# A change to a kernel

A Trainium2 kernel in raw Bass. Each change is traced through the code before it is run; then its result is given, and at the end why.

## The inputs

From the reference program:

~~~python
kernel_name = 'mk_sandwich_d1_jaxref_r8_db61d0'
~~~

The reference program's inputs, by name, type and shape:

~~~text
L0_attn_x: float32 [16, 256, 128]
L0_attn_ln1_g: float32 [2, 128]
L0_attn_ln1_b: float32 [2, 128]
L0_attn_wq: float32 [2, 128, 128]
L0_attn_bq: float32 [2, 128]
L0_attn_wk: float32 [2, 128, 128]
L0_attn_bk: float32 [2, 128]
L0_attn_wv: float32 [2, 128, 128]
L0_attn_bv: float32 [2, 128]
L0_attn_wo: float32 [2, 128, 128]
L0_attn_bo: float32 [2, 128]
L0_attn_ln2_g: float32 [2, 128]
L0_attn_ln2_b: float32 [2, 128]
L0_attn_w1: float32 [2, 128, 512]
L0_attn_b1: float32 [2, 512]
L0_attn_w2: float32 [2, 512, 128]
L0_attn_b2: float32 [2, 128]
L0_attn_lnf_g: float32 [128]
L0_attn_lnf_b: float32 [128]
L0_ffn_w_router: float32 [128, 32]
L0_ffn_w_gate: float32 [32, 128, 128]
L0_ffn_w_up: float32 [32, 128, 128]
L0_ffn_w_down: float32 [32, 128, 128]
~~~

## The kernel

This version passes the check below. Parts that the changes do not touch are left out, as marked.

~~~python
from contextlib import ExitStack
import numpy as np
import concourse.bass as bass
from concourse import mybir
F32 = mybir.dt.float32
BF16 = mybir.dt.bfloat16
U32 = mybir.dt.uint32
ALU = mybir.AluOpType
ACT = mybir.ActivationFunctionType
AX = mybir.AxisListType
P = 128
NB, T = 16, 256
H, HD = 16, 8
L = 2
FF = 512
NCH = FF // P
E, CAP = 32, 160
NT = NB * T // P
HALF = CAP // 2
# ... lines 20 to 24 left out
ROW_PROD = 64
ROW_ALL = 112
ROW_MAX = 113
# ... lines 28 to 34 stand in the diff
    krows = np.zeros((P, T), np.float32)
    for j in range(N_MASK):
        qrows[ROW_MASK + j, [3 * j, P + 1 + 3 * j]] = 1.0
        krows[ROW_MASK + j] = np.where(q < P, np.where(q > 3 * j, BIG, 0.0), np.where(q > P + 1 + 3 * j, BIG, 0.0))
    qrows[ROW_ALL] = (q % 3 == 0) & (q < P)
    krows[ROW_ALL] = np.where(q >= P, BIG, 0.0)
    krows[ROW_MAX:ROW_MAX + 3] = 1.0
# ... lines 42 to 49 stand in the diff
def item_at(n):
    if n < 0 or n > 2 * NB + 3 or n in (1, 3, 2 * NB, 2 * NB + 2):
# ... lines 52 to 54 left out
class Step:
    def __init__(self, s=None, i=None, c=0):
        def at(d):
            if i is None:
                return item_at(s + d)
# ... lines 60 to 73 stand in the diff
        _build(nc, ctx, ins, out)
def _build(nc, ctx, ins, out):
    def sb(name, shape, dt=F32):
        return ctx.enter_context(nc.sbuf_tensor(name, shape, dt))
# ... lines 78 to 80 left out
    def sem(name):
        if name not in sems:
            sems[name] = ctx.enter_context(nc.semaphore(name))
# ... lines 84 to 96 stand in the diff
    XR = sb("x_inner", [P, NT * P])
    qst = [sb(f"q_stack{p}", [P, H, T], BF16) for p in range(2)]
    kst = [sb(f"k_stack{p}", [P, H, T], BF16) for p in range(2)]
    vpad = [sb(f"v_pad{p}", [P, 2, H, 32]) for p in range(2)]
    probs = sb("probs", [P, 8, 2 * T])
    hn = sb("hn", [P, 2, P])
    hT = sb("hT", [P, T])
    qk32 = sb("qk32", [P, 2 * T])
    rest = sb("rest", [P, 2 * T])
    parts = sb("parts", [P, 3, 2 * T], BF16)
# ... lines 107 to 110 left out
    yraw = sb("yraw", [P, 2 * T])
    rden = sb("rden", [P, 2 * H])
    yn = sb("yn", [P, 2 * H, HD])
    yT = sb("yT", [P, T])
# ... lines 115 to 120 stand in the diff
    rs = {k: sb(f"rs_{k}", [P, 2, 2]) for k in bn}
    consts = {k: sb(f"c_{k}", [P, v.shape[1]]) for k, v in constants().items()}
    ident = consts["ident"]
# ... lines 124 to 127 left out
    wq = [sb(f"wq{l}", [P, P]) for l in range(L)]
    wk = [sb(f"wk{l}", [P, P]) for l in range(L)]
    wv = [sb(f"wv{l}", [P, P]) for l in range(L)]
# ... lines 131 to 143 stand in the diff
    logits = sb("logits", [P, NT * E])
# ... lines 145 to 161 left out
    sm_ps = [ps(f"sm_ps{i}", [P, 2, T]) for i in range(2)]
    pv_ps = ps("pv_ps", [P, 2 * T])
    mt_ps = ps("mt_ps", [P, 2, 512], BF16)
    ma_ps = ps("ma_ps", [P, 512])
    mb_ps = ps("mb_ps", [P, 512])
    block = ctx.enter_context(nc.Block())
    def x_of(buf, b):
        if isinstance(b, int):
            return buf[:, b * 2 * P:(b + 1) * 2 * P]
        return buf[:, bass.ds(b * (2 * P), 2 * P)]
    def tiles(ap):
        return ap.rearrange("p (t c) -> p t c", t=2)
    def tile_of(buf, b, t):
        if isinstance(b, int):
# ... lines 176 to 189 stand in the diff
        buf = (qst[0], qst[1], kst[0], kst[1])[q]
        return buf[0:HALF, :, :].rearrange("p h t -> p (h t)").bitcast(F32).rearrange("p (n c) -> p n c", c=P)
    def sync_tail(sp):
        sp.wait_ge(sem("scattered"), 16 * NT)
        for q in range(4):
            rows = xbuf_d[q * 8 * CAP:(q + 1) * 8 * CAP, :].rearrange("(n p) c -> p n c", p=HALF)
            sp.dma_start(expert_rows(q), rows).then_inc(sem(f"buf_in{q}"), 16)
        for e in range(E):
            sp.wait_ge(sem("y_out"), e + 1)
            rows = ybuf_d[e * CAP:(e + 1) * CAP, :].rearrange("(n p) c -> p n c", p=HALF)
# ... lines 200 to 209 left out
        pool.wait_ge(sem("xt"), NB)
# ... lines 211 to 273 left out
        link(dve.tensor_reduce(small["rev"][:, :], cd, AX.X, ALU.max))
        dve.tensor_tensor(oh, cd, wide(small["rev"][:, :]), ALU.is_equal).then_inc(sem("onehot"), 1)
# ... lines 276 to 279 left out
        for m, bank in enumerate((ma_ps, mb_ps)):
# ... lines 281 to 287 left out
        for m, bank in enumerate(sm_ps):
# ... lines 289 to 300 left out
        link(dve.tensor_tensor(small["to"][:, :], small["slot"][:, :], consts["dump"][:, :], ALU.subtract))
        link(dve.tensor_tensor(small["to"][:, :], small["to"][:, :], small["taken"][:, :], ALU.mult))
        link(dve.tensor_tensor(slot_in[:, :], small["to"][:, :], consts["dump"][:, :], ALU.add))
# ... lines 304 to 340 left out
        pe.wait_ge(sem("xt"), NB)
        pe.wait_ge(sem("exp"), 16 * 2 * NB)
        pe.wait_ge(sem("maxed"), 16 * 2 * NB)
        pe.wait_ge(sem("ffn_out"), 2 * NB)
# ... lines 345 to 355 left out
                pe.wait_ge(sem("gelu"), 4 * 2 * NB)
# ... lines 357 to 367 left out
        for m, bank in enumerate((ma_ps, mb_ps)):
# ... lines 369 to 402 left out
    def _(sp):
        xv = ins["L0_attn_x"].rearrange("b (t p) c -> p (b t) c", p=P)
        xo = XO[:, :].rearrange("p (n c) -> p n c", c=P)
        sp.dma_start(xo[:, 0:2, :], xv[:, 0:2, :]).then_inc(sem("x_first"), 16)
# ... lines 407 to 438 stand in the diff
            sp.dma_start(w[:, :, :], ins["L0_ffn_w_" + name].rearrange("e h f -> h e f")).then_inc(sem("experts_in"), 16)
        sp.wait_ge(sem("zeroed"), 1)
# ... lines 441 to 443 left out
        sp.dma_start(ybuf_d[DUMP:DUMP + P, :], zero[:, 0:P]).then_inc(sem("dram_zero"), 16)
# ... lines 445 to 460 stand in the diff
                         nm_rows[:, g, :]).then_inc(sem(f"max_in{g}"), 16)
        def step(w, _):
            if w.next is not None:
                read_stack(w.next, 1)
            if w.cur is not None:
                max_rows(w.cur, 1)
# ... lines 467 to 479 stand in the diff
                read_stack(w.proj, 0)
        run_steps(sp, step)
        sync_tail(sp)
    @block.gpsimd
    def _(pool):
# ... lines 485 to 495 left out
        pool.wait_ge(sem("scratch"), 1)
        def rstd(key, o, count):
            pool.wait_ge(sem(f"mv_{key}"), count)
            pool.tensor_tensor(rs[key][:, :, 0:1], mv[key][:, :, 1:2], eps_mh[:, :, 0:1], ALU.add).then_inc(sem(f"ve_{key}"), 1)
            pool.wait_ge(sem(f"ve_{key}"), o + 1)
            pool.tensor_tensor(rs[key][:, :, 1:2], rs[key][:, :, 0:1], eps_mh[:, :, 1:2], ALU.pow).then_inc(sem(f"rs_{key}"), 1)
        def normalize(key, o, count, dst, src, done):
            rstd(key, o, count)
            pool.tensor_tensor(dst, src, mv[key][:, :, 0:1].to_broadcast([P, 2, P]), ALU.subtract).then_inc(sem(f"sub_{key}"), 1)
            pool.wait_ge(sem(f"sub_{key}"), o + 1)
            pool.wait_ge(sem(f"rs_{key}"), o + 1)
# ... lines 507 to 521 stand in the diff
                pool.wait_ge(sem("f1_norm"), f + 1)
                pool.tensor_tensor(fin[:, :, :], fin[:, :, :], lnf[:, 0:1, :].to_broadcast([P, 2, P]), ALU.mult).then_inc(sem("f1_g"), 1)
                pool.wait_ge(sem("f1_g"), f + 1)
                pool.tensor_tensor(fin[:, :, :], fin[:, :, :], lnf[:, 1:2, :].to_broadcast([P, 2, P]), ALU.add).then_inc(sem("f1_b"), 1)
            if w.proj is not None:
                o = w.proj.o
                pool.wait_ge(sem("qk32"), o + 1)
# ... lines 529 to 535 stand in the diff
                normalize("f2", f, 2 * f + 2, fin[:, :, :], fin[:, :, :], "f2_norm")
# ... lines 537 to 554 stand in the diff
    def _(dve):
        dve.wait_ge(sem("setup_in"), 16 * N_LOADS)
        dve.tensor_copy(identb[:, :], ident[:, :]).then_inc(sem("dve_const"), 1)
        dve.tensor_copy(trib[:, :], consts["tri"][:, :]).then_inc(sem("dve_const"), 1)
        dve.memset(onesb[:, :], 1.0).then_inc(sem("dve_const"), 1)
        dve.memset(scratch[:, :], 0.0).then_inc(sem("scratch"), 1)
# ... lines 561 to 567 stand in the diff
                    last = dve.tensor_copy(buf[p][0:ROWS, h:h + 4, :],
                                           consts[key][0:ROWS, :].rearrange("p (o t) -> p o t", o=1).to_broadcast([ROWS, 4, T]))
        last.then_inc(sem("stack_const"), 1)
        for l in range(L):
# ... lines 572 to 577 stand in the diff
                src = buf[:, t, :] if b is None else tile_of(buf, b, t)
                dve.bn_stats(bn[key][:, t, :], src).then_inc(sem(f"bn_{key}"), 1)
        def aggregate(key, o):
            dve.wait_ge(sem(f"bn_{key}"), 2 * o + 2)
            hold(dve, o)
            for t in range(2):
                dve.bn_aggr(mv[key][:, t, :], bn[key][:, t, :]).then_inc(sem(f"mv_{key}"), 1)
# ... lines 585 to 587 left out
            dve.wait_ge(sem("maxed"), 16 * item.o + 8 * g + 8)
# ... lines 589 to 599 left out
        def minus_max_rows(item, g):
            c = 2 * item.o + g
            dve.wait_ge(sem("nm_mm"), c + 1)
            if due(16 * item.o):
                dve.wait_ge(sem(f"max_in{g}"), 16 * item.o)
            dve.tensor_copy(nm_rows[:, g, :], mt_ps[0:48, g, 0:P]).then_inc(sem("nm_rows"), 1)
        def step(w, _):
            for j in range(H):
                if w.next is not None:
                    o = w.next.o
                    dve.wait_ge(sem("sm_mm"), 16 * o + j + 1)
# ... lines 611 to 631 stand in the diff
                    src = ma_ps[:, :].rearrange("p (n r) -> p n r", r=32)
                    dve.reciprocal(rden[:, :].rearrange("p (n u) -> p n u", u=2), src[:, :, 16:18]).then_inc(sem("rden"), 1)
                    dve.wait_ge(sem("rden"), a.o + 1)
                    if due(a.o):
                        dve.wait_ge(sem("ynt_mm"), a.o)
                    dve.tensor_tensor(yn[:, :, :].rearrange("p (n u) d -> p n u d", u=2),
# ... lines 638 to 692 stand in the diff
    def _(act):
        def step(w, _):
            for j in range(H):
# ... lines 696 to 707 left out
                    act.activation(yraw[:, :], pv_ps[:, :], ACT.Copy).then_inc(sem("yraw"), 1)
                if j == 1 and w.next is not None:
# ... lines 710 to 714 left out
                    for u in range(2):
                        dst = vpad[c.p][:, :, :, :].rearrange("p t (n u) c -> p t n u c", u=2)[:, :, :, u, 8 * u:8 * u + HD]
# ... lines 717 to 764 stand in the diff
    @block.tensor
    def _(pe):
        pe.wait_ge(sem("setup_in"), 16 * N_LOADS)
# ... lines 768 to 775 stand in the diff
                b = a if masked else 1 - a
                x, y = (kst, qst) if transposed else (qst, kst)
                last = pe.matmul(bank[:, a, b * P:(b + 1) * P], x[item.p][rows, h, a * P:(a + 1) * P],
                                 y[item.p][rows, h, b * P:(b + 1) * P], start=True, stop=True)
            return last
        def weigh(item, q):
            pe.wait_ge(sem("exp"), 16 * item.o + 4 * q + 4)
            if q == 0:
                if due(item.o):
                    pe.wait_ge(sem("yraw"), item.o)
# ... lines 786 to 792 stand in the diff
                                     start=(u == 0 and t == 0), stop=(u == 1 and t == 1),
                                     tile_position=(0, 32 * g), skip_group_check=True)
            last.then_inc(sem("pv_mm"), 1)
        def turn_maxima(item, g):
            c = 2 * item.o + g
            pe.wait_ge(sem("nm_parts"), c + 1)
            if due(c):
# ... lines 800 to 812 stand in the diff
                        pe.wait_ge(sem("v_in"), k.o + 1)
# ... lines 814 to 862 stand in the diff
                        last = pe.transpose(mb_ps[:, t * P:(t + 1) * P], hn[:, t, :], ident[:, :])
# ... lines 864 to 873 stand in the diff
                        last = pe.transpose(ma_ps[:, m * P:(m + 1) * P], yraw[:, n * P:(n + 1) * P], ident[:, :])
                    last.then_inc(sem("yt_mm"), 1)
                if j == 4 and w.proj is not None:
                    c = w.proj
                    pe.wait_ge(sem("hT"), c.o + 1)
                    for side, wt in enumerate((wq, wk)):
                        last = pe.matmul(mb_ps[:, side * T:(side + 1) * T], wt[c.l][:, :], hT[:, :], start=True, stop=True)
# ... lines 881 to 927 stand in the diff
                                 "w1", "b1", "w2", "b2", "lnf_g", "lnf_b")]
# ... lines 929 to 943 left out
~~~

## The check

Each version is built for the chip and then run in the instruction-level simulator with its race detector on. The run must end, and the outputs must be finite and agree with the reference within bounds. A version can fail by a data race, a semaphore race, a deadlock, NaN or inf, wrong values, a read of memory that it has not written, or a refusal by the build. The simulator fills memory that was never written with NaN and refuses most reads of bytes that still belong to an earlier tile.

## Change 1, to the kernel above

~~~diff
--- before.py
+++ after.py
@@ -28,7 +28,7 @@
 ROWS = 116
 BLOCKS = [(0, 0), (0, 1), (0, 2), (1, 0), (1, 1), (2, 0)]
 DUMP = E * CAP
-FIRST_LOOP, LAST_LOOP = 3, 13
+FIRST_LOOP, LAST_LOOP = 4, 13
 def constants():
     q = np.arange(T)
     qrows = np.zeros((P, T), np.float32)
@@ -42,8 +42,10 @@
     ident = np.eye(P, dtype=np.float32)
     tri = np.triu(np.ones((P, P), np.float32))
     rev = np.tile(E - np.arange(E, dtype=np.float32), (P, 1))
+    order = np.arange(P).reshape(2, 2, 4, HD).transpose(0, 2, 1, 3).reshape(-1)
+    perm = np.eye(P, dtype=np.float32)[:, order]
     dump = DUMP + np.arange(NT, dtype=np.float32)[None, :] * P + np.arange(P, dtype=np.float32)[:, None]
-    return {"qrows": qrows, "krows": krows, "ident": ident, "tri": tri, "rev": rev, "dump": dump}
+    return {"qrows": qrows, "krows": krows, "ident": ident, "tri": tri, "rev": rev, "dump": dump, "perm": perm}
 class Item:
     def __init__(self, n, o, b, layer, parity):
         self.n, self.o, self.b, self.l, self.p = n, o, b, layer, parity
@@ -60,14 +62,17 @@
             k = c + d
             b = i + k // 2 if k % 2 == 0 else i + (k - 5) // 2
             return Item(None, 2 * i + (k - 2), b, k % 2, k % 2)
+        self.pre = at(3)
+        self.raw = self.pre if self.pre is not None and self.pre.l == 0 else None
+        self.proj = at(2)
+        self.next = at(1)
         self.cur = at(0)
-        self.next = at(1)
-        self.proj = at(2)
-        raw = at(4)
-        self.raw = raw if raw is not None and raw.l == 0 else None
         self.post = at(-1)
         self.last = at(-2)
-        self.final = self.last if self.last is not None and self.last.l == 1 else None
+        self.old = at(-3)
+        old, oldest = self.old, at(-4)
+        self.final = old if old is not None and old.l == 1 else None
+        self.router = oldest if oldest is not None and oldest.l == 1 else None
 def build(nc, ins, out):
     ctx = ExitStack()
     with ctx:
@@ -84,13 +89,16 @@
         return sems[name]
     def due(value):
         return not isinstance(value, int) or value > 0
+    n_holds = [0]
     def hold(eng, value):
         if value is not None and not isinstance(value, int):
+            n_holds[0] += 1
+            to = scratch[:, n_holds[0]:n_holds[0] + 1]
             if eng is nc.vector:
-                eng.tensor_copy(scratch[:, 0:1], scratch[:, 1:2])
+                eng.tensor_copy(to, scratch[:, 0:1])
             else:
-                eng.tensor_tensor(scratch[:, 2:3], scratch[:, 3:4], scratch[:, 4:5], ALU.add)
-    parts_d = [nc.dram_tensor(f"parts_d{p}", (2, 3, HD, H, T), BF16, kind="Internal").ap() for p in range(2)]
+                eng.tensor_tensor(to, scratch[:, 0:1], scratch[:, 0:1], ALU.add)
+    parts_d = [nc.dram_tensor(f"parts_d{p}", (3, 2, HD, H, T), BF16, kind="Internal").ap() for p in range(2)]
     xbuf_d = nc.dram_tensor("xbuf_d", (DUMP + NB * T, P), F32, kind="Internal").ap()
     ybuf_d = nc.dram_tensor("ybuf_d", (DUMP + P, P), F32, kind="Internal").ap()
     XO = sb("x_outer", [P, NT * P])
@@ -115,6 +123,7 @@
     hn2 = sb("hn2", [P, 2, P])
     h2T = sb("h2T", [P, T])
     gel = sb("gel", [P, NCH, T])
+    w_in = gel[:, :, :].rearrange("p k t -> p (k t)").rearrange("p (n c) -> p n c", c=P)
     fin = sb("fin", [P, 2, P])
     bn = {k: sb(f"bn_{k}", [P, 2, 6]) for k in ("raw", "proj", "post", "f1", "f2", "f3")}
     mv = {k: sb(f"mv_{k}", [P, 2, 2]) for k in bn}
@@ -131,13 +140,13 @@
     wo = [sb(f"wo{l}", [P, P]) for l in range(L)]
     w1 = [sb(f"w1{l}", [P, FF]) for l in range(L)]
     w2 = [sb(f"w2{l}", [P, NCH, P]) for l in range(L)]
-    cols = [sb(f"cols{l}", [P, 7 + NCH]) for l in range(L)]
+    cols = sb("cols", [P, 7 + NCH, L])
     bo_row = [sb(f"bo_row{l}", [P, 2, P]) for l in range(L)]
     b2_row = [sb(f"b2_row{l}", [P, 2, P]) for l in range(L)]
     lnf = sb("lnf", [P, 2, P])
     wr = sb("wr", [P, E])
     zero = sb("zero", [P, 512])
-    scratch = sb("scratch", [P, 5])
+    scratch = sb("scratch", [P, 64])
     wgate = sb("wgate", [P, E, P])
     wup = sb("wup", [P, E, P])
     wdown = sb("wdown", [P, E, P])
@@ -176,14 +185,14 @@
             return buf[:, (2 * b + t) * P:(2 * b + t + 1) * P]
         return buf[:, bass.ds(b * (2 * P) + t * P, P)]
     def run_steps(eng, step):
-        for s in range(-4, 2 * FIRST_LOOP):
+        for s in range(-3, 2 * FIRST_LOOP):
             step(Step(s), None)
         with eng.Fori(FIRST_LOOP, LAST_LOOP + 1) as i:
             for c in range(2):
                 step(Step(i=i, c=c), (i, c))
-        for s in range(2 * LAST_LOOP + 2, 2 * NB + 6):
+        for s in range(2 * LAST_LOOP + 2, 2 * NB + 8):
             step(Step(s), None)
-    N_LOADS = 6 + L * (4 + 48 + 6 + NCH + 4) + 3
+    N_LOADS = len(consts) + L * (6 + 2 + 1 + 4) + 5 + 3
     def xt_tile(n):
         return XR[:, n * P:(n + 1) * P]
     def expert_rows(q):
@@ -407,32 +416,26 @@
         loads = []
         for k in consts:
             loads.append((consts[k][:, :], ins["const_" + k]))
+        for n, name in ((0, "ln1_g"), (1, "ln1_b"), (4, "ln2_g"), (5, "ln2_b"), (6, "bv")):
+            loads.append((cols[:, n, :].rearrange("p (l o) -> p l o", o=1), ins["L0_attn_" + name].rearrange("l (p o) -> p l o", o=1)))
         for l in range(L):
-            col = lambda name: ins["L0_attn_" + name][l].rearrange("(p o) -> p o", o=1)
             row = lambda name: ins["L0_attn_" + name][l:l + 1, :].to_broadcast([P, P])
-            loads += [(wq[l][:, :], ins["L0_attn_wq"][l]), (wk[l][:, :], ins["L0_attn_wk"][l]),
-                      (w1[l][:, :], ins["L0_attn_w1"][l]),
-                      (w2[l][:, :, :], ins["L0_attn_w2"][l].rearrange("(k p) n -> p k n", p=P))]
-            for s in range(2):
-                for u in range(2):
-                    for g in range(4):
-                        a = 64 * s + 16 * g + 8 * u
-                        c = 64 * s + 32 * u + 8 * g
-                        loads.append((wv[l][:, a:a + HD], ins["L0_attn_wv"][l][:, c:c + HD]))
-                        loads.append((wo[l][a:a + HD, :], ins["L0_attn_wo"][l][c:c + HD, :]))
-                        loads.append((cols[l][a:a + HD, 6:7], col("bv")[c:c + HD, :]))
-            for n, name in enumerate(("ln1_g", "ln1_b", "bq", "bk", "ln2_g", "ln2_b")):
-                loads.append((cols[l][:, n:n + 1], col(name)))
-            for c in range(NCH):
-                loads.append((cols[l][:, 7 + c:8 + c], ins["L0_attn_b1"][l, c * P:(c + 1) * P].rearrange("(p o) -> p o", o=1)))
+            for n, name in ((2, "bq"), (3, "bk")):
+                loads.append((cols[:, n, l:l + 1], ins["L0_attn_" + name][l].rearrange("(h d o) -> d h o", h=H, o=1)))
+            for n, name in enumerate(("wq", "wk", "wv", "wo")):
+                loads.append((w_in[:, 4 * l + n, :], ins["L0_attn_" + name][l]))
+            loads += [(w1[l][:, :], ins["L0_attn_w1"][l]),
+                      (w2[l][:, :, :], ins["L0_attn_w2"][l].rearrange("(k p) n -> p k n", p=P)),
+                      (cols[:, 7:7 + NCH, l:l + 1], ins["L0_attn_b1"][l].rearrange("(k p o) -> p k o", p=P, o=1))]
             for t in range(2):
                 loads.append((bo_row[l][:, t, :], row("bo")))
                 loads.append((b2_row[l][:, t, :], row("b2")))
         loads.append((lnf[:, 0, :], ins["L0_attn_lnf_g"].rearrange("(o c) -> o c", o=1).to_broadcast([P, P])))
         loads.append((lnf[:, 1, :], ins["L0_attn_lnf_b"].rearrange("(o c) -> o c", o=1).to_broadcast([P, P])))
         loads.append((wr[:, :], ins["L0_ffn_w_router"]))
-        for dst, src in loads:
-            sp.dma_start(dst, src).then_inc(sem("setup_in"), 16)
+        with nc.allow_non_contiguous_dma(reason="a vector goes to one element a partition"):
+            for dst, src in loads:
+                sp.dma_start(dst, src).then_inc(sem("setup_in"), 16)
         assert len(loads) == N_LOADS, len(loads)
         sp.dma_start(xo[:, 2:, :], xv[:, 2:, :]).then_inc(sem("x_rest"), 16)
         for w, name in ((wgate, "gate"), (wup, "up"), (wdown, "down")):
@@ -445,16 +448,17 @@
         def read_stack(item, g):
             hs = slice(8 * g, 8 * g + 8)
             d = parts_d[item.p]
-            if due(16 * item.o - 32 + 8 * g + 8):
+            sp.wait_ge(sem("stack_const"), 1)
+            if g == 0:
+                sp.wait_ge(sem("parts_out"), 16 * item.o + 16)
+            if (g == 1 or isinstance(item.o, int)) and due(16 * item.o - 32 + 8 * g + 8):
                 sp.wait_ge(sem("st_mm"), 16 * item.o - 32 + 8 * g + 8)
-            sp.wait_ge(sem("stack_const"), 1)
-            sp.wait_ge(sem("parts_out"), 96 * item.o + 96)
-            for n, (a, _) in enumerate(BLOCKS):
-                sp.dma_start(qst[item.p][ROW_PROD + 8 * n:ROW_PROD + 8 * n + 8, hs, :],
-                             d[0, a][:, hs, :]).then_inc(sem(f"stack_in{g}"), 16)
-            for n, m in ((0, 3), (3, 2), (5, 1)):
-                sp.dma_start(kst[item.p][ROW_PROD + 8 * n:ROW_PROD + 8 * (n + m), hs, :],
-                             d[1, 0:m].rearrange("a d h t -> (a d) h t")[:, hs, :]).then_inc(sem(f"stack_in{g}"), 16)
+            for n, m, a in ((0, 3, 0), (3, 2, 1), (5, 1, 2)):
+                rows = slice(ROW_PROD + 8 * n, ROW_PROD + 8 * (n + m))
+                q = d[a, 0:1][:, :, hs, :].rearrange("n d h t -> n d (h t)")
+                sp.dma_start(qst[item.p][rows, hs, :], q.to_broadcast([m, HD, 8 * T])).then_inc(sem(f"stack_in{g}"), 16)
+                k = d[0:m, 1][:, :, hs, :].rearrange("n d h t -> n d (h t)")
+                sp.dma_start(kst[item.p][rows, hs, :], k).then_inc(sem(f"stack_in{g}"), 16)
         def max_rows(item, g):
             sp.wait_ge(sem("nm_rows"), 2 * item.o + g + 1)
             sp.dma_start(qst[item.p][ROW_MAX:ROW_MAX + 3, 8 * g:8 * g + 8, :],
@@ -467,13 +471,11 @@
             if w.proj is not None:
                 c = w.proj
                 if isinstance(c.o, int):
-                    if due(144 * (c.o - 1)):
-                        sp.wait_ge(sem("stack_in1"), 144 * (c.o - 1))
+                    if due(96 * (c.o - 1)):
+                        sp.wait_ge(sem("stack_in1"), 96 * (c.o - 1))
                 sp.wait_ge(sem("parts"), c.o + 1)
-                for a in range(3):
-                    for side in range(2):
-                        sp.dma_start(parts_d[c.p][side, a].rearrange("d h t -> h d t"),
-                                     parts[:, a, side * T:(side + 1) * T]).then_inc(sem("parts_out"), 16)
+                sp.dma_start(parts_d[c.p].rearrange("a s d h t -> (d h) (a s) t"),
+                             parts[:, :, :].rearrange("p a (s t) -> p (a s) t", s=2)).then_inc(sem("parts_out"), 16)
             if w.next is not None:
                 max_rows(w.next, 0)
             if w.proj is not None:
@@ -507,15 +509,9 @@
             hold(pool, o)
             pool.tensor_tensor(dst, dst, rs[key][:, :, 1:2].to_broadcast([P, 2, P]), ALU.mult).then_inc(sem(done), 1)
         def step(w, _):
-            if w.proj is not None:
-                o = w.proj.o
-                if due(o):
-                    pool.wait_ge(sem("hn_mm"), o)
-                normalize("proj", o, 2 * o + 2, hn[:, :, :], tiles(x_of(XR, w.proj.b)), "hn")
-            if w.post is not None:
-                a = w.post
-                pool.wait_ge(sem("setup_bo"), L)
-                pool.tensor_tensor(tiles(x_of(XR, a.b)), tiles(x_of(XR, a.b)), bo_row[a.l][:, :, :], ALU.add).then_inc(sem("bo_add"), 1)
+            if w.router is not None:
+                f = w.router.b
+                normalize("f3", f, 2 * f + 2, tiles(x_of(XR, f)), tiles(x_of(XO, f)), "xt")
             if w.final is not None:
                 f = w.final.b
                 normalize("f1", f, 2 * f + 2, fin[:, :, :], tiles(x_of(XR, f)), "f1_norm")
@@ -529,7 +525,12 @@
                 if due(o):
                     pool.wait_ge(sem("part1"), o)
                 pool.tensor_tensor(rest[:, :], qk32[:, :], parts[:, 0, :], ALU.subtract).then_inc(sem("rest"), 1)
-                pool.wait_ge(sem("part1"), o + 1)
+            if w.post is not None:
+                a = w.post
+                pool.wait_ge(sem("setup_bo"), L)
+                pool.tensor_tensor(tiles(x_of(XR, a.b)), tiles(x_of(XR, a.b)), bo_row[a.l][:, :, :], ALU.add).then_inc(sem("bo_add"), 1)
+            if w.proj is not None:
+                pool.wait_ge(sem("part1"), w.proj.o + 1)
                 pool.tensor_tensor(parts[:, 2, :], rest[:, :], parts[:, 1, :], ALU.subtract).then_inc(sem("parts"), 1)
             if w.final is not None:
                 f = w.final.b
@@ -537,18 +538,20 @@
                 pool.wait_ge(sem("f2_norm"), f + 1)
                 hold(pool, f)
                 pool.tensor_tensor(tiles(x_of(XO, f)), tiles(x_of(XO, f)), fin[:, :, :], ALU.add).then_inc(sem("x_attn"), 1)
+            if w.raw is not None:
+                r = w.raw.b
+                normalize("raw", r, 2 * r + 2, tiles(x_of(XR, r)), tiles(x_of(XO, r)), "x_inner")
+            if w.pre is not None:
+                o = w.pre.o
+                if due(o):
+                    pool.wait_ge(sem("hn_mm"), o)
+                normalize("proj", o, 2 * o + 2, hn[:, :, :], tiles(x_of(XR, w.pre.b)), "hn")
             if w.post is not None:
                 a = w.post
                 if due(a.o):
                     pool.wait_ge(sem("hn2_mm"), a.o)
                 normalize("post", a.o, 2 * a.o + 2, hn2[:, :, :], tiles(x_of(XR, a.b)), "hn2")
                 pool.tensor_tensor(tiles(x_of(XR, a.b)), tiles(x_of(XR, a.b)), b2_row[a.l][:, :, :], ALU.add).then_inc(sem("b2_add"), 1)
-            if w.final is not None:
-                f = w.final.b
-                normalize("f3", f, 2 * f + 2, tiles(x_of(XR, f)), tiles(x_of(XO, f)), "xt")
-            if w.raw is not None:
-                r = w.raw.b
-                normalize("raw", r, 2 * r + 2, tiles(x_of(XR, r)), tiles(x_of(XO, r)), "x_inner")
         run_steps(pool, step)
         pool_tail(pool)
     @block.vector
@@ -561,7 +564,15 @@
         dve.memset(nm_parts[:, :, :, :], 0.0).then_inc(sem("scratch"), 1)
         dve.wait_ge(sem("scratch"), 2)
         for l in range(L):
-            dve.tensor_copy(yraw[:, l * P:(l + 1) * P], cols[l][:, 6:7].to_broadcast([P, P])).then_inc(sem("bv_wide"), 1)
+            for n, w in ((0, wq), (1, wk)):
+                dve.tensor_copy(w[l][:, :].rearrange("p (d h) -> p d h", h=H),
+                                w_in[:, 4 * l + n, :].rearrange("p (h d) -> p d h", h=H)).then_inc(sem("w_order"), 1)
+            for s in range(2):
+                half = slice(64 * s, 64 * s + 64)
+                dve.tensor_copy(wv[l][:, half].rearrange("p (g u d) -> p g u d", g=4, u=2),
+                                w_in[:, 4 * l + 2, half].rearrange("p (u g d) -> p g u d", g=4, u=2)).then_inc(sem("w_order"), 1)
+        for l in range(L):
+            dve.tensor_copy(yraw[:, l * P:(l + 1) * P], cols[:, 6, l:l + 1].to_broadcast([P, P])).then_inc(sem("bv_wide"), 1)
         for p in range(2):
             for buf, key in ((qst, "qrows"), (kst, "krows")):
                 for h in range(0, H, 4):
@@ -572,6 +583,9 @@
             dve.wait_ge(sem("bo_mm"), L)
             dve.tensor_tensor(bo_row[l][:, :, :], bo_row[l][:, :, :], ma_ps[:, l * P:(l + 1) * P].rearrange(
                 "p (o c) -> p o c", o=1).to_broadcast([P, 2, P]), ALU.add).then_inc(sem("setup_bo"), 1)
+        for l in range(L):
+            dve.wait_ge(sem("wo_order_mm"), L)
+            dve.tensor_copy(wo[l][:, :], mb_ps[:, l * P:(l + 1) * P]).then_inc(sem("w_order"), 1)
         def stats(key, buf, b):
             hold(dve, b)
             for t in range(2):
@@ -611,21 +625,32 @@
                     dve.tensor_reduce(maxes[w.next.p][:, j, :], sm_ps[j % 2][:, :, :], AX.X, ALU.max).then_inc(sem("maxed"), 1)
                 if j == 0 and w.cur is not None:
                     minus_max(w.cur, 1)
-                if j == 0 and w.proj is not None:
-                    if w.proj.l == 0:
-                        dve.wait_ge(sem("x_inner"), w.proj.b + 1)
-                    if due(w.proj.o):
-                        dve.wait_ge(sem("sub_proj"), w.proj.o)
-                    stats("proj", XR, w.proj.b)
-                if j == 1 and w.proj is not None:
-                    aggregate("proj", w.proj.o)
-                if j == 2 and w.cur is not None:
+                if j == 1 and w.router is not None:
+                    f = w.router.b
+                    dve.wait_ge(sem("x_attn"), f + 1)
+                    if due(f):
+                        dve.wait_ge(sem("sub_f3"), f)
+                    stats("f3", XO, f)
+                    aggregate("f3", f)
+                if j == 1 and w.final is not None:
+                    f = w.final.b
+                    dve.wait_ge(sem("ffn_out"), w.final.o + 1)
+                    if due(f):
+                        dve.wait_ge(sem("sub_f1"), f)
+                    stats("f1", XR, f)
+                    aggregate("f1", f)
+                if j == 3 and w.cur is not None:
                     minus_max_rows(w.cur, 1)
-                if j == 2 and w.last is not None:
-                    e = w.last
-                    dve.wait_ge(sem("w2_mm"), e.o + 1)
-                    dve.wait_ge(sem("b2_add"), e.o + 1)
-                    dve.tensor_tensor(x_of(XR, e.b), ma_ps[:, 0:2 * P], x_of(XR, e.b), ALU.add).then_inc(sem("ffn_out"), 1)
+                if j == 2 and w.raw is not None:
+                    r = w.raw.b
+                    if isinstance(r, int) and r == 0:
+                        dve.wait_ge(sem("x_first"), 16)
+                    elif isinstance(r, int) and r == 1:
+                        dve.wait_ge(sem("x_rest"), 16)
+                    if due(r):
+                        dve.wait_ge(sem("sub_raw"), r)
+                    stats("raw", XO, r)
+                    aggregate("raw", r)
                 if j == 4 and w.post is not None:
                     a = w.post
                     dve.wait_ge(sem("yt_mm"), a.o + 1)
@@ -638,55 +663,44 @@
                                       src[:, :, 0:16].rearrange("p n (u d) -> p n u d", u=2),
                                       rden[:, :].rearrange("p (n u o) -> p n u o", u=2, o=1).to_broadcast([P, H, 2, HD]),
                                       ALU.mult).then_inc(sem("yn"), 1)
-                if j == 5 and w.final is not None:
-                    f = w.final.b
-                    dve.wait_ge(sem("ffn_out"), w.final.o + 1)
-                    if due(f):
-                        dve.wait_ge(sem("sub_f1"), f)
-                    stats("f1", XR, f)
-                    aggregate("f1", f)
-                if j == 6 and w.proj is not None:
+                if j == 7 and w.proj is not None:
                     dve.wait_ge(sem("rest"), w.proj.o + 1)
                     dve.tensor_copy(parts[:, 1, :], rest[:, :]).then_inc(sem("part1"), 1)
                 if j == 8 and w.next is not None:
                     minus_max(w.next, 0)
-                if j == 9 and w.post is not None:
-                    a = w.post
-                    dve.wait_ge(sem("wo_mm"), a.o + 1)
-                    dve.wait_ge(sem("bo_add"), a.o + 1)
-                    dve.tensor_tensor(x_of(XR, a.b), ma_ps[:, 0:2 * P], x_of(XR, a.b), ALU.add).then_inc(sem("attn_out"), 1)
-                    dve.wait_ge(sem("attn_out"), a.o + 1)
-                    if due(a.o):
-                        dve.wait_ge(sem("sub_post"), a.o)
-                    stats("post", XR, a.b)
-                if j == 10 and w.post is not None:
-                    aggregate("post", w.post.o)
-                if j == 10 and w.next is not None:
-                    minus_max_rows(w.next, 0)
-                if j == 11 and w.final is not None:
+                if j == 8 and w.final is not None:
                     f = w.final.b
                     dve.wait_ge(sem("f1_b"), f + 1)
                     if due(f):
                         dve.wait_ge(sem("sub_f2"), f)
                     stats("f2", fin, None)
                     aggregate("f2", f)
-                if j == 15 and w.final is not None:
-                    f = w.final.b
-                    dve.wait_ge(sem("x_attn"), f + 1)
-                    if due(f):
-                        dve.wait_ge(sem("sub_f3"), f)
-                    stats("f3", XO, f)
-                    aggregate("f3", f)
-                if j == 15 and w.raw is not None:
-                    r = w.raw.b
-                    if isinstance(r, int) and r == 0:
-                        dve.wait_ge(sem("x_first"), 16)
-                    elif isinstance(r, int) and r == 1:
-                        dve.wait_ge(sem("x_rest"), 16)
-                    if due(r):
-                        dve.wait_ge(sem("sub_raw"), r)
-                    stats("raw", XO, r)
-                    aggregate("raw", r)
+                if j == 10 and w.next is not None:
+                    minus_max_rows(w.next, 0)
+            if w.last is not None:
+                e = w.last
+                dve.wait_ge(sem("w2_mm"), e.o + 1)
+                dve.wait_ge(sem("b2_add"), e.o + 1)
+                dve.tensor_tensor(x_of(XR, e.b), ma_ps[:, 0:2 * P], x_of(XR, e.b), ALU.add).then_inc(sem("ffn_out"), 1)
+            if w.pre is not None:
+                if w.pre.l == 0:
+                    dve.wait_ge(sem("x_inner"), w.pre.b + 1)
+                elif w.last is not None:
+                    dve.wait_ge(sem("ffn_out"), w.last.o + 1)
+                if due(w.pre.o):
+                    dve.wait_ge(sem("sub_proj"), w.pre.o)
+                stats("proj", XR, w.pre.b)
+                aggregate("proj", w.pre.o)
+            if w.post is not None:
+                a = w.post
+                dve.wait_ge(sem("wo_mm"), a.o + 1)
+                dve.wait_ge(sem("bo_add"), a.o + 1)
+                dve.tensor_tensor(x_of(XR, a.b), ma_ps[:, 0:2 * P], x_of(XR, a.b), ALU.add).then_inc(sem("attn_out"), 1)
+                dve.wait_ge(sem("attn_out"), a.o + 1)
+                if due(a.o):
+                    dve.wait_ge(sem("sub_post"), a.o)
+                stats("post", XR, a.b)
+                aggregate("post", a.o)
         run_steps(dve, step)
         vector_tail(dve)
     @block.scalar
@@ -717,48 +731,48 @@
                         src = ma_ps[:, 0:2 * P].rearrange("p (t n u d) -> p t n u d", t=2, u=2, d=HD)[:, :, :, u, :]
                         last = act.activation(dst, src, ACT.Copy)
                     last.then_inc(sem("v_in"), 1)
-                if j == 3 and w.proj is not None:
+                if j == 2 and w.proj is not None:
                     c = w.proj
                     act.wait_ge(sem("hn_mm"), c.o + 1)
                     if due(c.o):
                         act.wait_ge(sem("v_mm"), c.o)
-                    act.activation(hT[:, :], mb_ps[:, 0:T], ACT.Identity, scale=cols[c.l][:, 0:1],
-                                   bias=cols[c.l][:, 1:2]).then_inc(sem("hT"), 1)
-                if j == 5 and w.proj is not None:
+                    act.activation(hT[:, :], mb_ps[:, 0:T], ACT.Identity, scale=cols[:, 0, c.l:c.l + 1],
+                                   bias=cols[:, 1, c.l:c.l + 1]).then_inc(sem("hT"), 1)
+                if j == 4 and w.proj is not None:
                     c = w.proj
                     act.wait_ge(sem("qk_mm"), c.o + 1)
                     if due(c.o):
                         act.wait_ge(sem("rest"), c.o)
-                    if due(96 * c.o):
-                        act.wait_ge(sem("parts_out"), 96 * c.o)
+                    if due(16 * c.o):
+                        act.wait_ge(sem("parts_out"), 16 * c.o)
                     for side in range(2):
                         half = slice(side * T, (side + 1) * T)
-                        bias = cols[c.l][:, 2 + side:3 + side]
+                        bias = cols[:, 2 + side, c.l:c.l + 1]
                         act.activation(qk32[:, half], mb_ps[:, half], ACT.Identity, bias=bias)
                         last = act.activation(parts[:, 0, half], mb_ps[:, half], ACT.Identity, bias=bias)
                     last.then_inc(sem("qk32"), 1)
-                if j == 7 and w.post is not None:
-                    a = w.post
-                    act.wait_ge(sem("ynt_mm"), a.o + 1)
-                    if due(a.o):
-                        act.wait_ge(sem("wo_mm"), a.o)
-                    act.activation(yT[:, :], mb_ps[:, 0:T], ACT.Copy).then_inc(sem("yT"), 1)
-                if j == 13 and w.post is not None:
-                    a = w.post
+                if j == 6 and w.last is not None:
+                    a = w.last
                     act.wait_ge(sem("hn2_mm"), a.o + 1)
                     if due(2 * a.o):
                         act.wait_ge(sem("u_mm"), 2 * a.o)
-                    act.activation(h2T[:, :], mb_ps[:, 0:T], ACT.Identity, scale=cols[a.l][:, 4:5],
-                                   bias=cols[a.l][:, 5:6]).then_inc(sem("h2T"), 1)
-                if j == 15 and w.post is not None:
-                    a = w.post
+                    act.activation(h2T[:, :], mb_ps[:, 0:T], ACT.Identity, scale=cols[:, 4, a.l:a.l + 1],
+                                   bias=cols[:, 5, a.l:a.l + 1]).then_inc(sem("h2T"), 1)
+                if j == 8 and w.last is not None:
+                    a = w.last
                     if due(a.o):
                         act.wait_ge(sem("w2_mm"), a.o)
                     for c in range(NCH):
                         act.wait_ge(sem("u_mm"), 2 * a.o + 1 + c // 2)
                         src = (ma_ps, mb_ps)[c // 2]
                         act.activation(gel[:, c, :], src[:, (c % 2) * T:(c % 2 + 1) * T], ACT.Gelu,
-                                       bias=cols[a.l][:, 7 + c:8 + c]).then_inc(sem("gelu"), 1)
+                                       bias=cols[:, 7 + c, a.l:a.l + 1]).then_inc(sem("gelu"), 1)
+                if j == 13 and w.post is not None:
+                    a = w.post
+                    act.wait_ge(sem("ynt_mm"), a.o + 1)
+                    if due(a.o):
+                        act.wait_ge(sem("wo_mm"), a.o)
+                    act.activation(yT[:, :], mb_ps[:, 0:T], ACT.Copy).then_inc(sem("yT"), 1)
         act.wait_ge(sem("setup_in"), 16 * N_LOADS)
         run_steps(act, step)
         scalar_tail(act)
@@ -768,8 +782,12 @@
         pe.wait_ge(sem("dve_const"), 3)
         pe.wait_ge(sem("bv_wide"), L)
         for l in range(L):
-            pe.matmul(ma_ps[:, l * P:(l + 1) * P], yraw[:, l * P:(l + 1) * P], wo[l][:, :],
+            pe.matmul(ma_ps[:, l * P:(l + 1) * P], yraw[:, l * P:(l + 1) * P], w_in[:, 4 * l + 3, :],
                       start=True, stop=True).then_inc(sem("bo_mm"), 1)
+            pe.matmul(mb_ps[:, l * P:(l + 1) * P], consts["perm"][:, :], w_in[:, 4 * l + 3, :],
+                      start=True, stop=True).then_inc(sem("wo_order_mm"), 1)
+        pe.wait_ge(sem("setup_bo"), L)
+        pe.wait_ge(sem("w_order"), 5 * L)
         def scores(bank, item, h, maxima, masked, transposed):
             rows = slice(0 if masked else ROW_PROD, ROWS if maxima else ROW_MAX)
             for a in range(2):
@@ -786,7 +804,7 @@
             s, u = q // 2, q % 2
             for t in range(2):
                 for g in range(4):
-                    h = 16 * 0 + 8 * s + 4 * u + g
+                    h = 8 * s + 4 * u + g
                     last = pe.matmul(pv_ps[32 * g:32 * g + 32, s * T:(s + 1) * T],
                                      vpad[item.p][:, t, 8 * s + 2 * g + u, :],
                                      probs[:, h % 8, t * T:(t + 1) * T],
@@ -800,13 +818,21 @@
                 pe.wait_ge(sem("nm_rows"), c)
             pe.transpose(mt_ps[:, g, 0:P], nm_parts[:, g, :, :].rearrange("p a b -> p (a b)"),
                          identb[:, :]).then_inc(sem("nm_mm"), 1)
+        def row_scores(k, h):
+            if h % 8 == 0:
+                if due(96 * (k.o + 1)):
+                    pe.wait_ge(sem(f"stack_in{h // 8}"), 96 * (k.o + 1))
+            if due(16 * k.o + h - 1):
+                pe.wait_ge(sem("maxed"), 16 * k.o + h - 1)
+            scores(sm_ps[h % 2], k, h, False, True, False)
+            scores(sm_ps[h % 2], k, h, False, False, False).then_inc(sem("sm_mm"), 1)
         def step(w, _):
             for j in range(H):
                 if w.cur is not None:
                     k = w.cur
                     if j % 8 == 0:
-                        if due(144 * (k.o + 1)):
-                            pe.wait_ge(sem(f"stack_in{j // 8}"), 144 * (k.o + 1))
+                        if due(96 * (k.o + 1)):
+                            pe.wait_ge(sem(f"stack_in{j // 8}"), 96 * (k.o + 1))
                         if due(16 * (k.o + 1)):
                             pe.wait_ge(sem(f"max_in{j // 8}"), 16 * (k.o + 1))
                     if j == 0:
@@ -814,49 +840,33 @@
                     if due(16 * k.o + j - 1):
                         pe.wait_ge(sem("exp"), 16 * k.o + j - 1)
                     scores(st_ps[j % 2], k, j, True, True, True)
-                if w.next is not None:
-                    k = w.next
-                    if j % 8 == 0:
-                        if due(144 * (k.o + 1)):
-                            pe.wait_ge(sem(f"stack_in{j // 8}"), 144 * (k.o + 1))
-                    if due(16 * k.o + j - 1):
-                        pe.wait_ge(sem("maxed"), 16 * k.o + j - 1)
-                    scores(sm_ps[j % 2], k, j, False, True, False)
-                    scores(sm_ps[j % 2], k, j, False, False, False).then_inc(sem("sm_mm"), 1)
+                if w.next is not None and j <= 10:
+                    row_scores(w.next, j)
                 if w.cur is not None:
                     scores(st_ps[j % 2], w.cur, j, True, False, True).then_inc(sem("st_mm"), 1)
+                if w.next is not None and j in (10, 11, 12):
+                    for h in {10: (11, 12, 13), 11: (14,), 12: (15,)}[j]:
+                        row_scores(w.next, h)
                 if j == 1 and w.post is not None:
                     weigh(w.post, 3)
-                if j == 1 and w.cur is not None:
-                    turn_maxima(w.cur, 1)
                 if j == 1 and w.next is not None:
                     c = w.next
                     if w.last is not None:
-                        pe.wait_ge(sem("gelu"), 4 * w.last.o + 2)
+                        pe.wait_ge(sem("attn_out"), w.last.o + 1)
                     else:
                         if due(c.o):
                             pe.wait_ge(sem("v_in"), c.o)
-                        if w.post is not None and due(w.post.o):
-                            pe.wait_ge(sem("ffn_out"), w.post.o)
+                        if w.old is not None:
+                            pe.wait_ge(sem("ffn_out"), w.old.o + 1)
                     for t in range(2):
                         last = pe.matmul(ma_ps[:, t * P:(t + 1) * P], hT[:, t * P:(t + 1) * P], wv[c.l][:, :],
                                          start=True, stop=True)
                     last.then_inc(sem("v_mm"), 1)
-                if j == 2 and w.last is not None:
-                    e = w.last
-                    if w.next is not None:
-                        pe.wait_ge(sem("v_in"), w.next.o + 1)
-                    pe.wait_ge(sem("gelu"), 4 * e.o + 4)
-                    for t in range(2):
-                        for c in range(NCH):
-                            last = pe.matmul(ma_ps[:, t * P:(t + 1) * P], gel[:, c, t * P:(t + 1) * P],
-                                             w2[e.l][:, c, :], start=(c == 0), stop=(c == NCH - 1))
-                    last.then_inc(sem("w2_mm"), 1)
+                if j == 2 and w.cur is not None:
+                    turn_maxima(w.cur, 1)
                 if j == 2 and w.proj is not None:
                     c = w.proj
-                    if w.last is not None:
-                        pe.wait_ge(sem("gelu"), 4 * w.last.o + 4)
-                    elif due(c.o):
+                    if due(c.o):
                         pe.wait_ge(sem("qk32"), c.o)
                     pe.wait_ge(sem("hn"), c.o + 1)
                     for t in range(2):
@@ -864,10 +874,12 @@
                     last.then_inc(sem("hn_mm"), 1)
                 if j == 3 and w.post is not None:
                     a = w.post
-                    if due(a.o):
-                        pe.wait_ge(sem("ffn_out"), a.o)
-                    if w.last is None and w.next is not None:
+                    if w.next is not None:
                         pe.wait_ge(sem("v_in"), w.next.o + 1)
+                    elif w.last is not None:
+                        pe.wait_ge(sem("attn_out"), w.last.o + 1)
+                    elif w.old is not None:
+                        pe.wait_ge(sem("ffn_out"), w.old.o + 1)
                     pe.wait_ge(sem("yraw"), a.o + 1)
                     for n in range(4):
                         m = 2 * (n % 2) + n // 2
@@ -881,47 +893,63 @@
                     last.then_inc(sem("qk_mm"), 1)
                 if j == 5 and w.cur is not None:
                     weigh(w.cur, 0)
-                if j == 6 and w.post is not None:
-                    a = w.post
+                if j == 6 and w.last is not None:
+                    a = w.last
                     if w.proj is not None:
                         pe.wait_ge(sem("qk32"), w.proj.o + 1)
+                    pe.wait_ge(sem("hn2"), a.o + 1)
+                    for t in range(2):
+                        last = pe.transpose(mb_ps[:, t * P:(t + 1) * P], hn2[:, t, :], ident[:, :])
+                    last.then_inc(sem("hn2_mm"), 1)
+                if j == 8 and w.last is not None:
+                    a = w.last
+                    if w.post is not None:
+                        pe.wait_ge(sem("yn"), w.post.o + 1)
+                    elif w.next is not None:
+                        pe.wait_ge(sem("v_in"), w.next.o + 1)
                     else:
-                        if due(4 * a.o):
-                            pe.wait_ge(sem("gelu"), 4 * a.o)
-                        if w.next is not None:
+                        pe.wait_ge(sem("attn_out"), a.o + 1)
+                    pe.wait_ge(sem("h2T"), a.o + 1)
+                    for m, bank in enumerate((ma_ps, mb_ps)):
+                        for c in range(2):
+                            last = pe.matmul(bank[:, c * T:(c + 1) * T], w1[a.l][:, (2 * m + c) * P:(2 * m + c + 1) * P],
+                                             h2T[:, :], start=True, stop=True)
+                        last.then_inc(sem("u_mm"), 1)
+                if j == 9 and w.cur is not None:
+                    weigh(w.cur, 1)
+                if j == 9 and w.next is not None:
+                    turn_maxima(w.next, 0)
+                if j == 12 and w.last is not None:
+                    e = w.last
+                    pe.wait_ge(sem("gelu"), 4 * e.o + 4)
+                    for t in range(2):
+                        for c in range(NCH):
+                            last = pe.matmul(ma_ps[:, t * P:(t + 1) * P], gel[:, c, t * P:(t + 1) * P],
+                                             w2[e.l][:, c, :], start=(c == 0), stop=(c == NCH - 1))
+                    last.then_inc(sem("w2_mm"), 1)
+                if j == 13 and w.cur is not None:
+                    weigh(w.cur, 2)
+                if j == 13 and w.post is not None:
+                    a = w.post
+                    if w.last is None:
+                        if w.proj is not None:
+                            pe.wait_ge(sem("qk32"), w.proj.o + 1)
+                        elif w.next is not None:
                             pe.wait_ge(sem("qk32"), w.next.o + 1)
                     pe.wait_ge(sem("yn"), a.o + 1)
                     yv = yn[:, :, :].rearrange("p (t m) d -> p t (m d)", t=2)
                     for t in range(2):
                         last = pe.transpose(mb_ps[:, t * P:(t + 1) * P], yv[:, t, :], ident[:, :])
                     last.then_inc(sem("ynt_mm"), 1)
-                if j == 8 and w.post is not None:
+                if j == 15 and w.post is not None:
                     a = w.post
+                    if w.last is not None:
+                        pe.wait_ge(sem("ffn_out"), w.last.o + 1)
                     pe.wait_ge(sem("yT"), a.o + 1)
                     for t in range(2):
                         last = pe.matmul(ma_ps[:, t * P:(t + 1) * P], yT[:, t * P:(t + 1) * P], wo[a.l][:, :],
                                          start=True, stop=True)
                     last.then_inc(sem("wo_mm"), 1)
-                if j == 9 and w.cur is not None:
-                    weigh(w.cur, 1)
-                if j == 9 and w.next is not None:
-                    turn_maxima(w.next, 0)
-                if j == 12 and w.post is not None:
-                    a = w.post
-                    pe.wait_ge(sem("hn2"), a.o + 1)
-                    for t in range(2):
-                        last = pe.transpose(mb_ps[:, t * P:(t + 1) * P], hn2[:, t, :], ident[:, :])
-                    last.then_inc(sem("hn2_mm"), 1)
-                if j == 13 and w.cur is not None:
-                    weigh(w.cur, 2)
-                if j == 14 and w.post is not None:
-                    a = w.post
-                    pe.wait_ge(sem("h2T"), a.o + 1)
-                    for m, bank in enumerate((ma_ps, mb_ps)):
-                        for c in range(2):
-                            last = pe.matmul(bank[:, c * T:(c + 1) * T], w1[a.l][:, (2 * m + c) * P:(2 * m + c + 1) * P],
-                                             h2T[:, :], start=True, stop=True)
-                        last.then_inc(sem("u_mm"), 1)
         run_steps(pe, step)
         tensor_tail(pe)
 _INS = ["L0_attn_" + n for n in ("x", "ln1_g", "ln1_b", "wq", "bq", "wk", "bk", "wv", "bv", "wo", "bo", "ln2_g", "ln2_b",
~~~

### Trace

1. Hunks in order.
- `FIRST_LOOP` goes from 3 to 4. New constant `perm`.
- `Step`: `pre`=+3, `raw` from `pre`, `old`=-3, `final` from `old`, `router` from -4.
- `hold` writes its own `scratch` column, and `scratch` widens to 64. `parts_d` becomes (3,2,HD,H,T).
- `w_in` aliases `gel`. `cols` becomes [P,11,L].
- Steps run -3..39, with a new `N_LOADS` and new loads.
- `read_stack`: 6 DMAs, so 96 per item. `parts_out` is one DMA, so 16 per item.
- Pool, DVE, ACT and PE steps are reordered. New semaphores `w_order` and `wo_order_mm`. New `row_scores`.

2. Load count. Constants 7, vectors 5, per layer 2+4+3+4=13, tail 3: total 41. The formula gives 7+2·13+5+3=41. The assert holds.

3. Loop range. For i=4, c=0, offset -4: k=-4, b=2, o=2. For c=1: k=-3, b=4+(-8)//2=0, o=3, layer 1, which is the first layer-1 item (n=5). For i=13, c=1, offset +3: k=4, b=15, n=30. The holes are 1, 3, 32 and 34; the loop touches n=4..30 and meets none. The last item n=35 is `router` at s=39, and `range(28, 40)` includes it.

4. Setup alias. `w_in` is 8×128 fp32 = 1024 columns, equal to `gel`'s 4×256.
- Readers are the DVE copies (4 `w_order` per layer) and the PE matmuls `bo_mm` and `wo_order_mm`.
- The `wo` copies add 1 per layer, so the total is 10 = `5 * L`. PE waits for it before any step.
- The first `gelu` write follows `u_mm`, which comes after that wait.
- The `wo` copy waits on `wo_order_mm` ≥ L, so both matmuls into `mb_ps` are complete.

5. Layout values.
- `wq` columns are now (d h), so `qk32` partitions are d·16+h. `bq` is loaded as "d h o" and the store uses "(d h)"; the three agree.
- `perm[k,m]`=1 where k=order[m]. order at (s,g,u,d) is 64s+32u+8g+d, the old `c`, so `wo` keeps its old row order.
- `bv` and the raw `wo` are both unpermuted in `bo_mm`, so the product is unchanged.
- q rows are part a repeated m times, k rows are parts 0..m-1. This gives (0,0),(0,1),(0,2),(1,0),(1,1),(2,0), which is `BLOCKS`.

6. DMA shapes. The `bq` load has destination [128,1] and source [8,16,1], 128 elements each. The q source leads with a zero step, and the Trainium skill, "DMA: Bandwidth & Descriptors", allows a source to repeat. Every SBUF side takes partitions from dim 0. How the builder pairs unequal shapes is not printed.

7. Which waits did `read_stack` lose? `parts_out` is now waited only for g=0. The g=1 call comes one step later on the same sequencer, behind that wait. In the loop, g=0 drops the `st_mm` wait of 16·o−24.
- At step s the g=0 call writes heads 0–7 of the stacks of parity s. `cur` (o−2) reads them at j=0..7.
- Before it, SP runs `max_rows(w.next, 0)`, which waits on `nm_rows`. That follows `nm_mm` from `turn_maxima(w.next, 0)` at PE j=9.
- That transpose comes after the j≤7 `st_mm` matmuls. The Trainium skill, "PSUM — Partial Sum Buffer", states that matmuls start and complete in program order. The overwrite is therefore ordered.

8. Counts on `stack_in`. The store into `parts_d[p]` at step s must follow the g=1 read of the same parity, issued in step s−1. Before the store, SP waits on `parts`. The chain is `parts` ← `qk32` ← `qk_mm` at PE j=4 of step s. PE waited on `stack_in1` ≥ 96·(o−1) at j=8 of step s−1, in `row_scores(w.next, 8)`. The next g=1 batch is issued at the start of step s. Earlier than that, in step s−1, SP waited on `nm_rows` from PE j=9, which lies past that wait, so only one batch can meet the count.

9. `mb_ps` within one step.
- j2 `hn_mm` follows j15 `wo_mm` of the step before, which waited on `yT`.
- j4 waits on `hT`, j6 on `qk32`, j8 on `h2T`.
- j13 follows j12's wait `gelu` ≥ 4e+4. With `last` None, it waits on `qk32` instead if `proj` or `next` exists.
- At s=4 `post`=3 is a hole and `last`=2. At s=5 `last` is None and `old`=2; `w2_mm` at s=4 j12 waited on all four gelus before j2 of s=5.

10. `ma_ps` within one step.
- j1 waits on `attn_out`, which DVE issued after its `ffn_out` wait.
- j3 waits on `v_in`, j8 on `yn`, j12 on `gelu`, j15 on `ffn_out`.
- At s=2, `last`=0 and `post` is None, so j8 waits on `v_in`. At s=3, `last` is None and `old`=0, so j1 waits on `ffn_out` ≥ 1.
- At s=33 `next` and `last` are holes, so j3 waits on `ffn_out` of `old`=30.

11. Can the early `row_scores` deadlock? PE j10 issues h=10..13, and h=13 needs `maxed` ≥ 16o+12, so DVE must finish j=11.
- DVE j8 needs `maxed` and `f1_b`. Pool produces `f1_b` early, after `mv_f1` from DVE j1.
- DVE j10 needs `nm_mm` from PE j9.
- h=15 at PE j12 needs DVE j13, which needs only `sm_mm`.
- PE j12's `gelu` wait needs ACT j8. ACT's exps need `st_mm` up to j8.
- PE j15 needs `ffn_out`. DVE reaches it after `sm_mm` h=15 and `w2_mm`, both from j12. No cycle forms.

12. Pool against DVE across the step end. Pool's order is f3, f1, `rest`, `bo_add`, `parts`, f2, raw, proj, post.
- DVE j7 `part1` needs `rest` ← `qk32` at ACT j4. PE j6 needs `hn2` from the step before.
- DVE's `pre` stats wait on `x_inner`, which Pool gives after f2 (DVE j8) and `mv_raw` (DVE j2).
- Pool's proj needs `mv_proj` from the DVE step end, and PE j2 of the next step needs `hn`. All arrows point forward.

13. XR hazards. A layer-1 `pre` at n=s+3 has b=(s−2)/2, the same batch as `last` n=s−2. The wait `ffn_out` ≥ `w.last.o + 1` covers the stats.
- That item's `bo_add` comes four steps later.
- `router` writes XR[f] after `sub_f1`, a step earlier, and its stats wait on `x_attn`.
- `hn` is rewritten after `hn_mm` ≥ o, and `hn2` after `hn2_mm` ≥ a.o, given at PE j6 of the same step.

14. `b2_add` follows the normalize that waited on `sub_post`, so XR's reader is done. `bo_add` of item a needs its `sub_proj`, waited on by Pool four steps earlier.

15. `hold` columns. Only the loop body counts, two c values each. Pool has at least 7 per step and DVE 12, so about 40, below 63, with a few in lines left out. Each column is rewritten on every trip by the same engine, with that engine's own semaphore waits in between. Column 0 was zeroed by the memset, and both engines wait on `scratch`.

16. ACT at setup. The first `hT` write waits on `hn_mm`. `yraw` as `bv_wide` is read by `bo_mm` before any `pv_mm`. The `parts` rewrite waits on `parts_out` ≥ 16·o, with one DMA in flight.

17. Weighing. No step found a certain fault. The riskiest new access is the in-loop `read_stack(w.proj, 0)` without `st_mm`; the wait `sp.wait_ge(sem("nm_rows"), ...)` in `max_rows(w.next, 0)` closes it. Remaining risk lies in the builder's handling of the new DMA patterns and in the wait budget of the loop, neither of which is printed. The forecast is a pass.

Verdict before the run: it passes the check (chance of passing: 57 in 100).

### Result

The version passed the check.

## Why change 1 passed

A near version failed with a data race:

~~~text
RaceCondition: Single-core race (core 0)
WRITE(scratch) without proper synchronization with prior op WRITE(scratch) which is DVE instruction #383, but this WRITE is only synchronized with DVE instructions through #382.
Prior Instruction I-2448 : DVE TensorCopy wait:S[bn_f3]>=R[DVE_tmp_2255] out=[dt.float32@scratch_set:[[5, 128], [1, 1]]] in=[dt.float32@scratch_set+1:[[5, 128], [1, 1]]] 
Current Instruction I-2458 : DVE TensorCopy wait:S[sub_raw]>=R[DVE_tmp_2455] out=[dt.float32@scratch_set:[[5, 128], [1, 1]]] in=[dt.float32@scratch_set+1:[[5, 128], [1, 1]]] 
~~~

From that version to this one:

~~~diff
--- before.py
+++ after.py
@@ -90,10 +90,13 @@
     def due(value):
         return not isinstance(value, int) or value > 0
+    n_holds = [0]
     def hold(eng, value):
         if value is not None and not isinstance(value, int):
+            n_holds[0] += 1
+            to = scratch[:, n_holds[0]:n_holds[0] + 1]
             if eng is nc.vector:
-                eng.tensor_copy(scratch[:, 0:1], scratch[:, 1:2])
+                eng.tensor_copy(to, scratch[:, 0:1])
             else:
-                eng.tensor_tensor(scratch[:, 2:3], scratch[:, 3:4], scratch[:, 4:5], ALU.add)
+                eng.tensor_tensor(to, scratch[:, 0:1], scratch[:, 0:1], ALU.add)
     parts_d = [nc.dram_tensor(f"parts_d{p}", (3, 2, HD, H, T), BF16, kind="Internal").ap() for p in range(2)]
     xbuf_d = nc.dram_tensor("xbuf_d", (DUMP + NB * T, P), F32, kind="Internal").ap()
@@ -144,5 +147,5 @@
     wr = sb("wr", [P, E])
     zero = sb("zero", [P, 512])
-    scratch = sb("scratch", [P, 5])
+    scratch = sb("scratch", [P, 64])
     wgate = sb("wgate", [P, E, P])
     wup = sb("wup", [P, E, P])
@@ -446,8 +449,9 @@
             hs = slice(8 * g, 8 * g + 8)
             d = parts_d[item.p]
-            if due(16 * item.o - 32 + 8 * g + 8):
+            sp.wait_ge(sem("stack_const"), 1)
+            if g == 0:
+                sp.wait_ge(sem("parts_out"), 16 * item.o + 16)
+            if (g == 1 or isinstance(item.o, int)) and due(16 * item.o - 32 + 8 * g + 8):
                 sp.wait_ge(sem("st_mm"), 16 * item.o - 32 + 8 * g + 8)
-            sp.wait_ge(sem("stack_const"), 1)
-            sp.wait_ge(sem("parts_out"), 16 * item.o + 16)
             for n, m, a in ((0, 3, 0), (3, 2, 1), (5, 1, 2)):
                 rows = slice(ROW_PROD + 8 * n, ROW_PROD + 8 * (n + m))
~~~

The weakest place is `hold`, the dummy instruction placed after waits inside the loop. The new order puts `router` and `raw` in the same loop step (c=1). DVE runs `aggregate("f3", f)` at j=1 and `stats("raw", XO, r)` at j=2, each with a `hold`.

In the near version both wrote `scratch[:, 0:1]`. The message names I-2448 (waiting on `bn_f3`) and I-2458 (waiting on `sub_raw`). The first is DVE #383, and the second was synchronized only through #382, likely the `bn_stats` that the `bn_f3` wait covers. The waits between them, `sm_mm` and `sub_raw`, come from earlier work on other engines.

The rule comes from the message: two DVE writes to the same bytes need a wait or an explicit drain between them. The Trainium skill, "VectorE: DVE Perf Modes", states this only for read-after-write. Both writes stored zero, so chip harm is unlikely (not run).

`to = scratch[:, n_holds[0]:n_holds[0] + 1]` gives every hold its own column. The printed lines use 24 of the 63 free columns in `[P, 64]`. A column is rewritten one trip later, behind the engine's own waits such as `rden`, `attn_out` or `ve_{key}`. After the setup memset, column 0 is only read. The other lines that differ, the waits in `read_stack`, belong to SP and touch no byte of `scratch`.

In the kernel before the change, the f3 statistics fell in c=1 and the raw ones in c=0. What ordered the holds across a step end likely lies in `minus_max`, which is mostly left out.

The trace in hindsight. Step 15 covered the deciding place, though step 17 ranked it below `read_stack`.

False steps:
- Step 15, "at least 7 per step and DVE 12, so about 40": `final` alternates with `router`/`raw`, giving Pool 5+4 and DVE 7+8, so 24.
- Step 10, at s=2 "j8 waits on `v_in`": `next`=3 is a hole, so it waits on `attn_out` ≥ 1.
- Step 10, at s=33 "`next` and `last` are holes": `last`=31 exists and `post`=32 is the hole. That branch fires at s=36 with `old`=33.
- Step 10, "after its `ffn_out` wait": at the step end DVE waits on `ffn_out` only for a layer-1 `pre`. PE's j15 wait closes it.
- Step 12, `x_inner` "after f2 (DVE j8)": `final` falls on even steps and `raw` on odd ones, so no f2 stands before `x_inner` in the same step.

Steps 6, 15 and 17 leaned on unprinted lines. The run settles the build's acceptance and the simulator's ordering and values on these inputs only.

To carry over. When a reordering brings two calls of a helper that writes a shared dummy location next to each other on one engine, check whether a wait covering the first write lies between them, or whether each call has its own bytes. In a two-phase loop body, work out per phase which optional items exist before counting or pairing such calls.
